# Earlier x1 transposes on the tensor and scalar engines, and preparation of the up and down weights spread over the first pipeline steps

A Trainium2 kernel in raw Bass, reviewed for correctness before it was run.

## The reference

~~~python
import numpy as np
import jax
import jax.numpy as jnp
def _softmax(x, axis=-1):
    return jax.nn.softmax(x, axis=axis)
def _gelu(x):
    return jax.nn.gelu(x, approximate=True)
def _silu(x):
    return jax.nn.silu(x)
def _sigmoid(x):
    return jax.nn.sigmoid(x)
def _layernorm(x, axis=-1, eps=1e-05):
    m = jnp.mean(x, axis=axis, keepdims=True)
    v = jnp.var(x, axis=axis, keepdims=True)
    return (x - m) / jnp.sqrt(v + eps)
def _scatter_add(tgt, idx, src, axis=0):
    return tgt.at[idx].add(src)
def _segment_sum(src, seg, n):
    return jax.ops.segment_sum(src, seg, n)
kernel_name = 'mk_flamingo_gated_d1_seqx_r8_39692e'
def setup_inputs(seed: int=0):
    np.random.seed(seed)
    _w = jnp.asarray
    def _rec_inputs():
        import jax
        import jax.numpy as jnp
        _rk = jax.random.key(seed)
        x = -0.0003929 + 0.9999 * jax.random.normal(jax.random.fold_in(_rk, 1), (32, 64, 512), jnp.float32)
        _lenS = 64 - jax.random.randint(jax.random.fold_in(_rk, 7), (32,), 0, max(1, 64 // 4) + 1, jnp.int32)
        _lenS2 = 64 - jax.random.randint(jax.random.fold_in(_rk, 8), (32,), 0, max(1, 64 // 4) + 1, jnp.int32)
        _ctx_1024P = jax.random.normal(jax.random.fold_in(_rk, 11), (32, 16, 128), jnp.float32)
        _ctx_1024c = jax.random.dirichlet(jax.random.fold_in(_rk, 511), 0.3 * jnp.ones((16,), jnp.float32), (32, 64))
        _ctx_1024t = jnp.einsum('bsk,bkd->bsd', _ctx_1024c, _ctx_1024P)
        _ctx_1024t = _ctx_1024t * jax.lax.rsqrt(jnp.mean(jnp.square(_ctx_1024t)) + 1e-12) * 0.953939
        ctx_1024 = -1.39393e-06 + 0.999914 * (_ctx_1024t + 0.3 * jax.random.normal(jax.random.fold_in(_rk, 611), (32, 64, 128), jnp.float32))
        _g = jax.random.normal(jax.random.fold_in(_rk, 9001), (2, 1), jnp.float32)
        _g = jnp.sign(_g) * jnp.maximum(jnp.abs(_g), 1.0) + (_g == 0) * 1.0
        g_xattn = _g[0]
        g_ffn = _g[1]
        return (x, ctx_1024, g_xattn, g_ffn)
    x, ctx_1024, g_xattn, g_ffn = _rec_inputs()
    def _L0_xattn_setup():
        import jax, jax.numpy as jnp
        import numpy as np
        import math
        DIM_V = 64
        key = jax.random.key(seed)
        k1, k2, k3, k4, k5, k6 = jax.random.split(key, 6)
        B, C, N, M = (8, DIM_V, 512, 128)
        pcd_up = jax.random.normal(k1, (B, C, N), dtype=jnp.float32)
        pcd_down = jax.random.normal(k2, (B, C, M), dtype=jnp.float32)
        s = 1.0 / math.sqrt(C)
        Wq = jax.random.normal(k3, (C, C), dtype=jnp.float32) * s
        Wk = jax.random.normal(k4, (C, C), dtype=jnp.float32) * s
        Wv = jax.random.normal(k5, (C, C), dtype=jnp.float32) * s
        Wskip = jax.random.normal(k6, (C, C), dtype=jnp.float32) * s
        return {'pcd_up': pcd_up, 'pcd_down': pcd_down, 'Wq': Wq, 'Wk': Wk, 'Wv': Wv, 'Wskip': Wskip}
    _L0_xattn_all = _L0_xattn_setup()
    _L0_xattn_in = {k: v for k, v in _L0_xattn_all.items() if k in ('Wq', 'Wk', 'Wv', 'Wskip')}
    del _L0_xattn_all
    def _L0_ffn_setup():
        import jax, jax.numpy as jnp
        import numpy as np
        B, L, H, Dh, M = (4, 256, 16, 32, 128)
        D = H * Dh
        key = jax.random.key(seed)
        kx, ku, kd, kp = jax.random.split(key, 4)
        x = jax.random.normal(kx, (B, L, D), dtype=jnp.float32)
        up = jax.random.normal(ku, (H, Dh, M), dtype=jnp.float32)
        down = jax.random.normal(kd, (H, M, Dh), dtype=jnp.float32)
        perm = jax.random.permutation(kp, D)
        return {'x': x, 'up': up, 'down': down, 'perm': perm}
    _L0_ffn_all = _L0_ffn_setup()
    _L0_ffn_in = {k: v for k, v in _L0_ffn_all.items() if k in ('up', 'down', 'perm')}
    del _L0_ffn_all
    return {'x': x, 'ctx_1024': ctx_1024, 'g_xattn': g_xattn, 'g_ffn': g_ffn, 'L0_xattn_Wq': _L0_xattn_in['Wq'], 'L0_xattn_Wk': _L0_xattn_in['Wk'], 'L0_xattn_Wv': _L0_xattn_in['Wv'], 'L0_xattn_Wskip': _L0_xattn_in['Wskip'], 'L0_ffn_up': _L0_ffn_in['up'], 'L0_ffn_down': _L0_ffn_in['down'], 'L0_ffn_perm': _L0_ffn_in['perm']}
def reference(x, ctx_1024, g_xattn, g_ffn, L0_xattn_Wq, L0_xattn_Wk, L0_xattn_Wv, L0_xattn_Wskip, L0_ffn_up, L0_ffn_down, L0_ffn_perm):
    import jax
    import jax.numpy as jnp
    def _L0_xattn_ref(pcd_up, pcd_down, Wq, Wk, Wv, Wskip):
        import jax, jax.numpy as jnp
        import numpy as np
        import math
        DIM_V = 64
        q = jnp.einsum('oc,bcn->bon', Wq, pcd_up)
        k = jnp.einsum('oc,bcm->bom', Wk, pcd_down)
        v = jnp.einsum('oc,bcm->bom', Wv, pcd_down)
        C = q.shape[1]
        scale = jnp.sqrt(jnp.asarray(C, dtype=q.dtype))
        energy = jnp.einsum('bcn,bcm->bnm', q, k) / scale
        attention = jax.nn.softmax(energy, axis=-1)
        x = jnp.einsum('bnm,bcm->bcn', attention, v)
        skip = jnp.einsum('oc,bcn->bon', Wskip, pcd_up)
        return skip + x
    def _L0_ffn_ref(x, up, down, perm):
        import jax, jax.numpy as jnp
        import numpy as np
        B, L, H, Dh, M = (4, 256, 16, 32, 128)
        D = H * Dh
        b, l, Dm = x.shape
        h, d = (up.shape[0], up.shape[1])
        unperm = jnp.argsort(perm)
        t = x.reshape(b * l, Dm)
        t = t[:, perm]
        t = t.reshape(b * l, h, d)
        t = jnp.einsum('bhd,hdm->bhm', t, up)
        t = jax.nn.gelu(t, approximate=False)
        t = jnp.einsum('bhm,hmd->bhd', t, down)
        t = t.reshape(b * l, h * d)
        t = t[:, unperm]
        out = t.reshape(b, l, Dm)
        return out
    x = x + jnp.tanh(g_xattn[0]) * _L0_xattn_ref(_layernorm(x, axis=-1), ctx_1024, L0_xattn_Wq, L0_xattn_Wk, L0_xattn_Wv, L0_xattn_Wskip)
    x = x + jnp.tanh(g_ffn[0]) * _L0_ffn_ref(_layernorm(x, axis=-1), L0_ffn_up, L0_ffn_down, L0_ffn_perm)
    return x
_drawn_inputs = setup_inputs
def setup_inputs(seed=0):
    import zlib
    import numpy as np
    out = dict(_drawn_inputs(seed))
    spreads = {}
    factors = {}
    for name, (base, spread) in spreads.items():
        noise = np.random.default_rng([zlib.crc32(name.encode()), seed]).standard_normal(out[name].shape)
        drawn = base * np.exp(spread * noise) if base else spread * noise
        out[name] = jnp.asarray(drawn.astype(out[name].dtype))
    for name, factor in factors.items():
        out[name] = (out[name] * factor).astype(out[name].dtype)
    return out
~~~

## The kernel before

This version passed the check below.

~~~python
from contextlib import ExitStack
import concourse.bass as bass
from concourse import mybir
from concourse.alu_op_type import AluOpType as ALU
ACT = mybir.ActivationFunctionType
AX = mybir.AxisListType
F32 = mybir.dt.float32
F32R = mybir.dt.float32r
I32 = mybir.dt.int32
U32 = mybir.dt.uint32
EPS = 1e-5
def build_block(nc, x_head, x_rest, ctx, perm, gates, wq, wk, wv_t, wskip_t, up, down, out):
    P = 128
    N, HEAD_ROWS = x_head.shape
    ROWS = HEAD_ROWS + x_rest.shape[1]
    M = ctx.shape[1]
    C = wq.shape[0]
    HEADS, DH, MH = up.shape
    NT = N // P
    PAIRS = ROWS // P
    CH = 512
    CHUNKS = ROWS // CH
    PPC = CH // P
    HPT = P // DH
    UNIT = 2 * 2 * M
    UNSTAGED = 5
    SCALE = 1.0 / float(C) ** 0.5
    es = ExitStack()
    def sb(name, shape, dt=F32):
        return es.enter_context(nc.sbuf_tensor(name, shape, dt))
    def sem(name):
        return es.enter_context(nc.semaphore(name))
    with es:
        xt = sb("xt", [P, NT, ROWS])
        x_rows = sb("x_rows", [P, PAIRS, N])
        stack = sb("stack", [P, 2 * NT, ROWS], F32R)
        x_stage = [sb(f"x_stage{s}", [P, NT, P]) for s in range(2)]
        ctx_stage = [sb(f"ctx_stage{s}", [P, M]) for s in range(2)]
        xn = [sb(f"xn{s}", [P, N]) for s in range(2)]
        x1 = [sb(f"x1_{s}", [P, N]) for s in range(2)]
        xn2 = [sb(f"xn2_{s}", [P, N]) for s in range(2)]
        kq = [sb(f"kq{s}", [P, 2, M]) for s in range(2)]
        vt = [sb(f"vt{s}", [P, 2, C]) for s in range(2)]
        probs = [sb(f"probs{h}", [P, 4, M]) for h in range(2)]
        pn = [[sb(f"pn{s}_{h}", [P, 4, M]) for h in range(2)] for s in range(2)]
        probs_t = [sb(f"probs_t{s}", [P, 2, NT, P]) for s in range(2)]
        high = [sb(f"high{s}", [P, NT, P], F32R) for s in range(2)]
        low = [sb(f"low{s}", [P, NT, P], F32R) for s in range(2)]
        neg_max = [sb(f"neg_max{h}", [P, 4]) for h in range(2)]
        sums = [sb(f"sums{h}", [P, 4]) for h in range(2)]
        inv_sum = [sb(f"inv_sum{h}", [P, 4]) for h in range(2)]
        bn1 = sb("bn1", [P, 6])
        bn2 = sb("bn2", [P, 6])
        stats1 = [sb(f"stats1_{s}", [P, 2]) for s in range(2)]
        stats2 = [sb(f"stats2_{s}", [P, 2]) for s in range(2)]
        var1 = sb("var1", [P, 1])
        var2 = sb("var2", [P, 1])
        rstd1 = [sb(f"rstd1_{s}", [P, 1]) for s in range(2)]
        rstd2 = [sb(f"rstd2_{s}", [P, 1]) for s in range(2)]
        minus_half = sb("minus_half", [P, 1])
        minus_one = sb("minus_one", [P, 1])
        eps = sb("eps", [P, 1])
        neg_mean2 = [sb(f"neg_mean2_{s}", [P, 1]) for s in range(2)]
        ident = sb("ident", [P, P])
        perm_sb = sb("perm_sb", [P, NT], I32)
        out_index = sb("out_index", [P, CHUNKS, NT], I32)
        gates_sb = sb("gates_sb", [P, 2])
        tanh_g = sb("tanh_g", [P, 2])
        wq_sb = sb("wq_sb", [C, C])
        wk_sb = sb("wk_sb", [C, 2, C])
        wkq = sb("wkq", [P, 2, C])
        wv_raw = sb("wv_raw", [P, 2, C])
        wv_sb = sb("wv_sb", [P, 2 * C])
        ws_raw = sb("ws_raw", [P, 2, C])
        ws_sb = sb("ws_sb", [P, 2 * C])
        up_raw = sb("up_raw", [P, HEADS, MH])
        up_high = sb("up_high", [P, HEADS, MH], F32R)
        up_low = sb("up_low", [P, HEADS, MH], F32R)
        down_sb = sb("down_sb", [P, HEADS, DH])
        x_flat = x_rows[:, :, :].rearrange("p a n -> p (a n)")
        hidden = [x_flat[:, g * CH:(g + 1) * CH] for g in range(2 * HPT)]
        result = [x_flat[:, (2 * HPT + g) * CH:(2 * HPT + g + 1) * CH] for g in range(4)]
        bank = [es.enter_context(nc.psum_tensor(f"bank{b}", [P, 512], F32)) for b in range(8)]
        score_bank = bank[0:2]
        probs_t_bank = bank[2:4]
        x1_bank, x_bank, kqv_bank, xn2_bank = bank[4:8]
        up_bank = bank[0:4]
        down_bank = [x1_bank, x_bank]
        s_perm = sem("perm_loaded")
        s_wkq = sem("wkq_loaded")
        s_gates = sem("gates_loaded")
        s_wvs = sem("wv_wskip_loaded")
        s_up = sem("up_loaded")
        s_down = sem("down_loaded")
        s_zero = sem("dve_zeroed")
        s_ident = sem("identity_made")
        s_half = sem("constants_set")
        s_index = sem("index_made")
        s_tanh = sem("tanh_made")
        s_wkq_mm = sem("wkq_multiplied")
        s_wkq_sb = sem("wkq_ready")
        s_wvs_sb = sem("wv_wskip_ready")
        s_up_high = sem("up_high_ready")
        s_up_low = sem("up_low_ready")
        s_down_sb = sem("down_ready")
        s_head = sem("x_head_gathered")
        s_rest = sem("x_rest_gathered")
        s_xstage = [sem(f"x_staged{s}") for s in range(2)]
        s_cstage = [sem(f"ctx_staged{s}") for s in range(2)]
        s_t0 = sem("x_transposed")
        s_xevac = sem("x_rows_stored")
        s_bn1a = sem("bn1_done")
        s_st1 = sem("stats1_done")
        s_var1 = sem("var1_done")
        s_rstd1 = sem("rstd1_done")
        s_xn = sem("xn_ready")
        s_kqv = sem("kq_v_multiplied")
        s_kq_sb = sem("kq_stored")
        s_vt_sb = sem("v_stored")
        s_score = sem("scores_ready")
        s_max = sem("max_ready")
        s_exp = sem("exp_done")
        s_inv = sem("inv_sum_ready")
        s_pn = sem("probs_normalised")
        s_pt = sem("probs_transposed")
        s_pt_sb = [sem(f"probs_t_stored{h}") for h in range(2)]
        s_skip = sem("skip_done")
        s_att = sem("attention_done")
        s_x1 = sem("x1_ready")
        s_bn2a = sem("bn2_done")
        s_st2 = sem("stats2_done")
        s_var2 = sem("var2_done")
        s_neg = sem("neg_mean2_ready")
        s_rstd2 = sem("rstd2_ready")
        s_xn2 = sem("xn2_ready")
        s_x1t = sem("x1_transposed")
        s_x1t_sb = sem("x1_t_stored")
        s_xn2t = sem("xn2_transposed")
        s_high = sem("high_ready")
        s_low = sem("low_ready")
        s_stack = [sem(f"stacked{s}") for s in range(2)]
        s_upmm = sem("up_multiplied")
        s_gelu = sem("gelu_done")
        s_downmm = sem("down_multiplied")
        s_res = sem("result_ready")
        s_out = [sem(f"result_stored{g}") for g in range(4)]
        block = es.enter_context(nc.Block())
        def pipeline(engine, step):
            for i in range(-1, 4):
                step(i, i % 2)
            with engine.Fori(2, PAIRS // 2 - 1) as k:
                for s in range(2):
                    step(2 * k + s, s)
            for i in range(PAIRS - 2, PAIRS + 3):
                step(i, i % 2)
        def has(q):
            return not isinstance(q, int) or 0 <= q < PAIRS
        def past(q, least):
            return not isinstance(q, int) or q >= least
        def pair_rows(q):
            return bass.ds(q * P, P)
        def staged(q, s, first=0):
            return 8 * (q - s - first) + 16
        def store_probs_t(engine, copy, q, s, h):
            if has(q):
                engine.wait_ge(s_pt, 2 * q + h + 1)
                if past(q, 2):
                    engine.wait_ge(s_att, q - 1)
                copy(probs_t[s][:, :, 2 * h:2 * h + 2, :].rearrange("m b t n -> m b (t n)"),
                     probs_t_bank[h][:, :].rearrange("m (b n) -> m b n", b=2)).then_inc(s_pt_sb[h], 1)
        @block.sync
        def _(sp):
            sp.dma_start(perm_sb[:, :], perm).then_inc(s_perm, 16)
            sp.dma_start(wq_sb[:, :], wq).then_inc(s_wkq, 16)
            sp.dma_start(gates_sb[:, :], gates.to_broadcast([P, 2])).then_inc(s_gates, 16)
            def stage(q, s):
                if has(q):
                    if past(q, UNSTAGED):
                        if past(q, UNSTAGED + 2):
                            sp.wait_ge(s_t0, q - 1)
                        sp.wait_ge(s_rest, 16 * NT)
                        sp.dma_start(x_stage[s][:, :, :], xt[:, :, pair_rows(q)]).then_inc(s_xstage[s], 16)
                    if past(q, 2):
                        sp.wait_ge(s_kqv, q - 1)
                    sp.dma_start(ctx_stage[s][:, :], ctx[pair_rows(q), :]).then_inc(s_cstage[s], 16)
            def step(i, s):
                if isinstance(i, int) and i == -1:
                    stage(0, 0)
                    for b in range(2):
                        half = slice(b * C, (b + 1) * C)
                        sp.dma_start(wv_raw[half, b, :], wv_t).then_inc(s_wvs, 16)
                        sp.dma_start(ws_raw[half, b, :], wskip_t).then_inc(s_wvs, 16)
                    stage(1, 1)
                    sp.wait_ge(s_zero, 1)
                    for b in range(2):
                        for r in range(2):
                            rows = slice(b * 2 * DH + r * DH, b * 2 * DH + (r + 1) * DH)
                            sp.dma_start(up_raw[rows, r::2, :], up[r::2, :, :].rearrange("h d m -> d h m"))\
                              .then_inc(s_up, 16)
                    sp.dma_start(down_sb[:, :, :], down.rearrange("h m d -> m h d")).then_inc(s_down, 16)
                    return
                stage(i + 2, s)
                if has(i - 3):
                    q = i - 3
                    sp.wait_ge(s_low, q + 1)
                    lo, hi = slice(0, 2 * DH), slice(2 * DH, P)
                    for dst, src, first in ((lo, (high, lo), 0), (hi, (low, lo), 0),
                                            (lo, (high, hi), 1), (hi, (low, hi), 1)):
                        part, rows = src
                        sp.dma_start(stack[dst, first::2, pair_rows(q)].bitcast(F32),
                                     part[1 - s][rows, :, :].bitcast(F32)).then_inc(s_stack[1 - s], 16)
            pipeline(sp, step)
        @block.gpsimd
        def _(pool):
            pool.memset(ident[:, :], 0.0).then_inc(s_ident, 1)
            pool.memset(minus_half[:, :], -0.5).then_inc(s_half, 1)
            pool.memset(minus_one[:, :], -1.0).then_inc(s_half, 1)
            pool.memset(eps[:, :], EPS).then_inc(s_half, 1)
            pool.wait_ge(s_ident, 1)
            pool.affine_select(out=ident[:, :], in_=ident[:, :], compare_op=ALU.not_equal, fill=1.0,
                               base=0, pattern=[[-1, P]], channel_multiplier=1).then_inc(s_ident, 1)
            pool.wait_ge(s_perm, 16)
            for t in range(NT):
                pool.indirect_dma_start(
                    xt[:, t, 0:HEAD_ROWS], None, x_head,
                    bass.IndirectOffsetOnAxis(ap=perm_sb[:, t:t + 1].bitcast(U32), axis=0)).then_inc(s_head, 16)
            for t in range(NT):
                pool.indirect_dma_start(
                    xt[:, t, HEAD_ROWS:ROWS], None, x_rest,
                    bass.IndirectOffsetOnAxis(ap=perm_sb[:, t:t + 1].bitcast(U32), axis=0)).then_inc(s_rest, 16)
            pool.wait_ge(s_half, 3)
            def rstd(var, stats, to, done_var, done, q):
                pool.tensor_tensor(var[:, :], stats[:, 1:2], eps[:, :], ALU.add).then_inc(done_var, 1)
                pool.wait_ge(done_var, q + 1)
                pool.tensor_tensor(to[:, :], var[:, :], minus_half[:, :], ALU.pow).then_inc(done, 1)
            def normalise(q, s, h):
                if has(q):
                    pool.wait_ge(s_inv, 2 * q + h + 1)
                    if past(q, 2):
                        pool.wait_ge(s_pt, 2 * q + h - 3)
                    pool.tensor_tensor(pn[s][h][:, :, :], probs[h][:, :, :],
                                       inv_sum[h][:, :].unsqueeze(2).to_broadcast([P, 4, M]),
                                       ALU.mult).then_inc(s_pn, 1)
            def step(i, s):
                if has(i - 2):
                    q = i - 2
                    pool.wait_ge(s_st2, q + 1)
                    if past(q, 2):
                        pool.wait_ge(s_xn2t, q - 1)
                    pool.tensor_tensor(neg_mean2[s][:, :], stats2[s][:, 0:1], minus_one[:, :], ALU.mult).then_inc(s_neg, 1)
                    rstd(var2, stats2[s], rstd2[s], s_var2, s_rstd2, q)
                    pool.wait_ge(s_half, 3)
                    pool.wait_ge(s_rstd2, q + 1)
                    pool.wait_ge(s_neg, q + 1)
                    pool.tensor_scalar(xn2[s][:, :], x1[s][:, :], neg_mean2[s][:, 0:1], rstd2[s][:, 0:1],
                                       ALU.add, ALU.mult).then_inc(s_xn2, 1)
                if has(i + 1):
                    q, o = i + 1, 1 - s
                    pool.wait_ge(s_st1, q + 1)
                    rstd(var1, stats1[o], rstd1[o], s_var1, s_rstd1, q)
                normalise(i, s, 0)
                normalise(i, s, 1)
            pipeline(pool, step)
            pool.wait_ge(s_index, CHUNKS)
            for c in range(CHUNKS):
                for t in range(NT):
                    tile = c * NT + t
                    pool.wait_ge(s_res, tile + 1)
                    pool.indirect_dma_start(
                        out, bass.IndirectOffsetOnAxis(ap=out_index[:, c, t:t + 1].bitcast(U32), axis=0),
                        result[tile % 4], None).then_inc(s_out[tile % 4], 16)
            for g in range(4):
                pool.wait_ge(s_out[g], 16 * CHUNKS * NT // 4)
        @block.tensor
        def _(pe):
            pe.wait_ge(s_ident, 2)
            pe.wait_ge(s_wkq, 48)
            pe.matmul(kqv_bank[:, 0:C], wk_sb[:, :, :].rearrange("o b c -> o (b c)"), wq_sb[:, :],
                      start=True, stop=True).then_inc(s_wkq_mm, 1)
            def transposes(to, of, cols=P):
                for t in range(NT):
                    last = pe.transpose(to[:, t * P:(t + 1) * P], of(t), ident[:, :])
                return last
            def scores(q, s, h):
                if has(q):
                    if h == 0:
                        if not past(q, 1):
                            pe.wait_ge(s_zero, 1)
                        pe.wait_ge(s_xn, q + 1)
                        pe.wait_ge(s_kq_sb, 2 * q + 2)
                    if past(q, 1):
                        pe.wait_ge(s_exp, 2 * q + h - 1)
                    for j in range(2):
                        t = 2 * h + j
                        last = pe.matmul(score_bank[h][:, j * 2 * M:(j + 1) * 2 * M], xn[s][:, t * P:(t + 1) * P],
                                         kq[s][:, :, :].rearrange("c b m -> c (b m)"), start=True, stop=True)
                    last.then_inc(s_score, 1)
            def probs_transposes(q, s, h):
                if has(q):
                    pe.wait_ge(s_pn, 2 * q + h + 1)
                    if past(q, 1):
                        pe.wait_ge(s_pt_sb[h], q)
                    for j in range(2):
                        for b in range(2):
                            at = (2 * b + j) * P
                            last = pe.transpose(probs_t_bank[h][:, at:at + P], pn[s][h][:, 2 * j + b, :], ident[:, :])
                    last.then_inc(s_pt, 1)
            def step(i, s):
                o = 1 - s
                scores(i, s, 0)
                if has(i + 1):
                    q = i + 1
                    if past(q, 4):
                        pe.wait_ge(s_x1t_sb, q - 3)
                    elif past(q, 1):
                        pe.wait_ge(s_xevac, q)
                    if past(q, UNSTAGED):
                        pe.wait_ge(s_xstage[o], staged(q, 1 - o, UNSTAGED))
                        transposes(x_bank, lambda t: x_stage[o][:, t, :]).then_inc(s_t0, 1)
                    else:
                        pe.wait_ge(s_head if q < PPC else s_rest, 16 * NT)
                        transposes(x_bank, lambda t: xt[:, t, q * P:(q + 1) * P]).then_inc(s_t0, 1)
                probs_transposes(i - 1, o, 0)
                probs_transposes(i - 1, o, 1)
                scores(i, s, 1)
                if has(i - 1):
                    if past(i - 1, 1):
                        pe.wait_ge(s_x1, i - 1)
                    pe.matmul(x1_bank[:, :], ws_sb[:, :], xn[o][:, :], start=True, stop=False,
                              skip_group_check=True).then_inc(s_skip, 1)
                if has(i - 2):
                    q = i - 2
                    pe.wait_ge(s_x1, q + 1)
                    if has(q + 3):
                        pe.wait_ge(s_xevac, q + 4)
                    else:
                        pe.wait_ge(s_x1t_sb, q)
                    transposes(x_bank, lambda t: x1[s][:, t * P:(t + 1) * P]).then_inc(s_x1t, 1)
                if has(i + 1):
                    q = i + 1
                    pe.wait_ge(s_cstage[o], staged(q, o))
                    if past(q, 1):
                        pe.wait_ge(s_kq_sb, 2 * q)
                        pe.wait_ge(s_vt_sb, q)
                    else:
                        pe.wait_ge(s_wkq_sb, 2)
                        pe.wait_ge(s_wvs_sb, 2)
                    pe.matmul(kqv_bank[:, 0:M], wkq[:, :, :].rearrange("c b e -> c (b e)"), ctx_stage[o][:, :],
                              start=True, stop=True)
                    pe.matmul(kqv_bank[:, M:M + 2 * C], ctx_stage[o][:, :], wv_sb[:, :],
                              start=True, stop=True).then_inc(s_kqv, 1)
                if has(i - 1):
                    q = i - 1
                    pe.wait_ge(s_vt_sb, q + 1)
                    pe.wait_ge(s_pt_sb[0], q + 1)
                    pe.wait_ge(s_pt_sb[1], q + 1)
                    for b in range(2):
                        last = pe.matmul(x1_bank[b * C:(b + 1) * C, :], vt[o][:, b, :],
                                         probs_t[o][:, b, :, :].rearrange("m t n -> m (t n)"),
                                         start=False, stop=True, skip_group_check=True)
                    last.then_inc(s_att, 1)
                if has(i - 2):
                    q = i - 2
                    pe.wait_ge(s_xn2, q + 1)
                    if past(q, 1):
                        pe.wait_ge(s_low, q)
                    transposes(xn2_bank, lambda t: xn2[s][:, t * P:(t + 1) * P]).then_inc(s_xn2t, 1)
            pipeline(pe, step)
            def up_tile(c, t):
                for h in range(t * HPT, (t + 1) * HPT):
                    if not isinstance(c, int) or c > 0 or h >= 4:
                        pe.wait_ge(s_gelu, c * HEADS + h - 3)
                    part = 2 * t + (h % HPT) // 2
                    for w, first in ((up_high, True), (up_low, False)):
                        last = pe.matmul(up_bank[h % 4][:, :], w[:, h, :], stack[:, part, bass.ds(c * CH, CH)],
                                         start=first, stop=not first)
                    last.then_inc(s_upmm, 1)
            def down_tile(c, t):
                pe.wait_ge(s_gelu, c * HEADS + (t + 1) * HPT)
                if not isinstance(c, int) or c > 0 or t >= 2:
                    pe.wait_ge(s_res, c * NT + t - 1)
                for g in range(HPT):
                    h = t * HPT + g
                    last = pe.matmul(down_bank[t % 2][g * DH:(g + 1) * DH, :], down_sb[:, h, :], hidden[h % (2 * HPT)],
                                     start=True, stop=True, skip_group_check=True)
                last.then_inc(s_downmm, 1)
            def chunk(c, last):
                for t in range(NT):
                    if t + 1 < NT:
                        up_tile(c, t + 1)
                    elif not last:
                        stacked(c + 1)
                        up_tile(c + 1, 0)
                    down_tile(c, t)
            def stacked(c):
                for s in range(2):
                    pe.wait_ge(s_stack[s], (c + 1) * (PPC // 2 * 4 * 16))
            pe.wait_ge(s_exp, 2 * PAIRS)
            pe.wait_ge(s_pt_sb[0], PAIRS)
            pe.wait_ge(s_pt_sb[1], PAIRS)
            pe.wait_ge(s_up_high, 1)
            pe.wait_ge(s_up_low, 1)
            stacked(0)
            up_tile(0, 0)
            pe.wait_ge(s_x1, PAIRS)
            pe.wait_ge(s_x1t_sb, PAIRS)
            pe.wait_ge(s_down_sb, 1)
            chunk(0, False)
            with pe.Fori(1, CHUNKS - 1) as c:
                chunk(c, False)
            chunk(CHUNKS - 1, True)
        @block.scalar
        def _(act):
            for b in range(2):
                act.dma_start(wk_sb[:, b, :], wk).then_inc(s_wkq, 16)
            act.wait_ge(s_gates, 16)
            act.activation(tanh_g[:, :], gates_sb[:, :], ACT.Tanh).then_inc(s_tanh, 1)
            act.wait_ge(s_wkq_mm, 1)
            act.activation(wkq[0:C, 0, :], kqv_bank[0:C, 0:C], ACT.Copy, scale=SCALE).then_inc(s_wkq_sb, 1)
            act.activation(wkq[C:P, 1, :], kqv_bank[C:P, 0:C], ACT.Copy, scale=SCALE).then_inc(s_wkq_sb, 1)
            def exps(q, h):
                if has(q):
                    act.wait_ge(s_max, 2 * q + h + 1)
                    if past(q, 1):
                        act.wait_ge(s_pn, 2 * q + h - 1)
                    for g in range(4):
                        last = act.activation(probs[h][:, g, :], score_bank[h][:, g * M:(g + 1) * M], ACT.Exp,
                                              bias=neg_max[h][:, g:g + 1], accum_out=sums[h][:, g:g + 1])
                    last.then_inc(s_exp, 1)
            def step(i, s):
                o = 1 - s
                if has(i + 1):
                    act.wait_ge(s_t0, i + 2)
                    act.activation(x_rows[:, bass.ds(i + 1, 1), :],
                                   x_bank[:, :].rearrange("p (a n) -> p a n", a=1), ACT.Copy).then_inc(s_xevac, 1)
                exps(i, 0)
                store_probs_t(act, act.copy, i - 1, o, 1)
                if has(i + 1):
                    q = i + 1
                    act.wait_ge(s_kqv, q + 1)
                    if past(q, 2):
                        act.wait_ge(s_score, 2 * q - 2)
                    for b in range(2):
                        half = slice(b * C, (b + 1) * C)
                        act.activation(kq[o][half, b, :], kqv_bank[half, 0:M], ACT.Copy).then_inc(s_kq_sb, 1)
                exps(i, 1)
                if has(i - 2):
                    q = i - 2
                    act.wait_ge(s_x1t, q + 1)
                    act.activation(xt[:, :, pair_rows(q)], x_bank[:, :].rearrange("p (t r) -> p t r", t=NT),
                                   ACT.Copy).then_inc(s_x1t_sb, 1)
                if has(i + 1):
                    q = i + 1
                    if past(q, 2):
                        act.wait_ge(s_att, q - 1)
                    act.activation(vt[o][:, :, :].rearrange("m b c -> m (b c)"), kqv_bank[:, M:M + 2 * C], ACT.Copy)\
                       .then_inc(s_vt_sb, 1)
                if isinstance(i, int) and i == 0:
                    act.wait_ge(s_up, 64)
                    act.activation(up_high[:, :, :], up_raw[:, :, :], ACT.Copy).then_inc(s_up_high, 1)
                if has(i - 2):
                    q = i - 2
                    act.wait_ge(s_xn2t, q + 1)
                    if past(q, 2):
                        act.wait_ge(s_stack[s], 32 * (q - s))
                    act.activation(high[s][:, :, :], xn2_bank[:, :].rearrange("p (t r) -> p t r", t=NT),
                                   ACT.Copy).then_inc(s_high, 1)
            pipeline(act, step)
            act.wait_ge(s_x1, PAIRS)
            def gelus(c):
                for h in range(HEADS):
                    act.wait_ge(s_upmm, c * HEADS + h + 1)
                    if not isinstance(c, int) or h >= 2 * HPT:
                        act.wait_ge(s_downmm, c * NT + h // HPT - 1)
                    act.activation(hidden[h % (2 * HPT)], up_bank[h % 4][:, :], ACT.Gelu).then_inc(s_gelu, 1)
            gelus(0)
            with act.Fori(1, CHUNKS) as c:
                gelus(c)
        @block.vector
        def _(dve):
            dve.memset(kq[0][0:C, 1, :], 0.0)
            dve.memset(kq[0][C:P, 0, :], 0.0)
            dve.memset(kq[1][0:C, 1, :], 0.0)
            dve.memset(kq[1][C:P, 0, :], 0.0)
            for w in (wkq, wv_raw, ws_raw):
                dve.memset(w[0:C, 1, :], 0.0)
                dve.memset(w[C:P, 0, :], 0.0)
            dve.memset(up_raw[:, :, :], 0.0).then_inc(s_zero, 1)
            dve.wait_ge(s_zero, 1)
            dve.wait_ge(s_tanh, 1)
            dve.wait_ge(s_wvs, 64)
            for to, w in ((wv_sb, wv_raw), (ws_sb, ws_raw)):
                dve.tensor_scalar(to[:, :], w[:, :, :].rearrange("p b c -> p (b c)"), tanh_g[:, 0:1], None, ALU.mult)\
                   .then_inc(s_wvs_sb, 1)
            def maxima(q, h):
                if has(q):
                    dve.wait_ge(s_score, 2 * q + h + 1)
                    dve.tensor_reduce(neg_max[h][:, :], score_bank[h][:, :].rearrange("n (g m) -> n g m", g=4),
                                      AX.X, ALU.max, negate=True).then_inc(s_max, 1)
            def inverses(q, h):
                if has(q):
                    dve.wait_ge(s_exp, 2 * q + h + 1)
                    dve.reciprocal(inv_sum[h][:, :], sums[h][:, :]).then_inc(s_inv, 1)
            def aggregate(bn, stats, done_bn, done, q):
                dve.wait_ge(s_zero, 1)
                dve.wait_ge(done_bn, q + 1)
                dve.bn_aggr(stats[:, :], bn[:, :]).then_inc(done, 1)
            def step(i, s):
                o = 1 - s
                if has(i - 2):
                    dve.wait_ge(s_x1, i - 1)
                    if past(i - 2, 1):
                        dve.wait_ge(s_st2, i - 2)
                    dve.bn_stats(bn2[:, :], x1[s][:, :]).then_inc(s_bn2a, 1)
                maxima(i, 0)
                if has(i - 2):
                    aggregate(bn2, stats2[s], s_bn2a, s_st2, i - 2)
                if has(i + 1):
                    q = i + 1
                    dve.wait_ge(s_xevac, q + 1)
                    if past(q, 1):
                        dve.wait_ge(s_st1, q)
                    if past(q, 2):
                        dve.wait_ge(s_xn, q - 1)
                    dve.bn_stats(bn1[:, :], x_rows[:, bass.ds(q, 1), :]).then_inc(s_bn1a, 1)
                store_probs_t(dve, dve.tensor_copy, i - 1, o, 0)
                if has(i + 1):
                    aggregate(bn1, stats1[o], s_bn1a, s_st1, q)
                maxima(i, 1)
                inverses(i, 0)
                if has(i - 3):
                    q = i - 3
                    dve.wait_ge(s_high, q + 1)
                    dve.tensor_tensor(low[o][:, :, :], xn2_bank[:, :].rearrange("p (t r) -> p t r", t=NT),
                                      high[o][:, :, :].bitcast(F32), ALU.subtract).then_inc(s_low, 1)
                if has(i + 1):
                    q = i + 1
                    dve.wait_ge(s_rstd1, q + 1)
                    if past(q, 2):
                        dve.wait_ge(s_skip, q - 1)
                    dve.tensor_scalar(xn[o][:, :].rearrange("p (a n) -> p a n", a=1), x_rows[:, bass.ds(q, 1), :],
                                      stats1[o][:, 0:1], rstd1[o][:, 0:1], ALU.subtract, ALU.mult).then_inc(s_xn, 1)
                inverses(i, 1)
                if has(i - 1):
                    q = i - 1
                    dve.wait_ge(s_att, q + 1)
                    if past(q, 2):
                        dve.wait_ge(s_x1t, q - 1)
                        dve.wait_ge(s_xn2, q - 1)
                    dve.tensor_tensor(x1[o][:, :].rearrange("p (a n) -> p a n", a=1), x_rows[:, bass.ds(q, 1), :],
                                      x1_bank[:, :].rearrange("p (a n) -> p a n", a=1), ALU.add).then_inc(s_x1, 1)
                if isinstance(i, int) and i == 0:
                    dve.wait_ge(s_up_high, 1)
                    dve.tensor_tensor(up_low[:, :, :], up_raw[:, :, :], up_high[:, :, :].bitcast(F32), ALU.subtract)\
                       .then_inc(s_up_low, 1)
                    dve.wait_ge(s_down, 16)
                    dve.tensor_scalar(down_sb[:, :, :], down_sb[:, :, :], tanh_g[:, 1:2], None, ALU.mult)\
                       .then_inc(s_down_sb, 1)
                    for c in range(CHUNKS):
                        dve.tensor_scalar(out_index[:, c, :], perm_sb[:, :], float(c * N), None, ALU.add)\
                           .then_inc(s_index, 1)
            pipeline(dve, step)
            def results(c):
                for t in range(NT):
                    tile = c * NT + t
                    dve.wait_ge(s_downmm, tile + 1)
                    if not isinstance(c, int):
                        dve.wait_ge(s_out[t % 4], 16 * c)
                    dve.tensor_tensor(result[t % 4].rearrange("p (a r) -> p a r", a=1),
                                      down_bank[t % 2][:, :].rearrange("p (a r) -> p a r", a=1),
                                      xt[:, t:t + 1, bass.ds(c * CH, CH)], ALU.add).then_inc(s_res, 1)
            dve.wait_ge(s_x1t_sb, PAIRS)
            results(0)
            with dve.Fori(1, CHUNKS) as c:
                results(c)
def kernel(x, ctx_1024, g_xattn, g_ffn, L0_xattn_Wq, L0_xattn_Wk, L0_xattn_Wv, L0_xattn_Wskip,
           L0_ffn_up, L0_ffn_down, L0_ffn_perm):
    import numpy as np
    from concourse import bacc
    from concourse.bass_utils import run_bass_kernel_spmd
    batches, channels, n = x.shape
    rows = batches * channels
    head = 512
    xt = np.asarray(x).reshape(rows, n).T
    ins = {
        "x_head": xt[:, :head],
        "x_rest": xt[:, head:],
        "ctx": np.asarray(ctx_1024).reshape(rows, -1),
        "perm": np.asarray(L0_ffn_perm).astype(np.int32).reshape(n // 128, 128).T,
        "gates": np.concatenate([np.asarray(g_xattn), np.asarray(g_ffn)]).reshape(1, 2),
        "wq": L0_xattn_Wq,
        "wk": L0_xattn_Wk,
        "wv_t": np.asarray(L0_xattn_Wv).T,
        "wskip_t": np.asarray(L0_xattn_Wskip).T,
        "up": L0_ffn_up,
        "down": L0_ffn_down,
    }
    nc = bacc.Bacc("TRN2", target_bir_lowering=False, num_devices=1)
    arrays, args = {}, {}
    for name, a in ins.items():
        a = np.ascontiguousarray(a)
        arrays[f"in_{name}"] = a
        args[name] = nc.dram_tensor(f"in_{name}", a.shape, mybir.dt.from_np(a.dtype), kind="ExternalInput").ap()
    chunk = 512
    out = nc.dram_tensor("out_0", (rows // chunk * n, chunk), F32, kind="ExternalOutput").ap()
    build_block(nc, out=out, **args)
    r = run_bass_kernel_spmd(nc, [arrays], core_ids=[0])
    y = r.results[0]["out_0"].reshape(rows // chunk, n, chunk)
    return np.ascontiguousarray(y.transpose(0, 2, 1)).reshape(batches, channels, n)
~~~

## The change

The change moves the transposes of x1 ahead of the second half of the scores on the tensor engine. The matching store into `xt` moves ahead of the key store and the second exponentials on the scalar engine, so `x_bank` is free sooner for the next pair. The split of the up weights into `up_high` and `up_low` is cut into `UP_PARTS = 4` slices of four heads, one for each of steps 0 to 3, so that no single step carries a long weight instruction. The scaling of `down_sb` and the making of `out_index` move to step 1.

~~~diff
--- before.py
+++ after.py
@@ -23,8 +23,9 @@
     PPC = CH // P
     HPT = P // DH
     UNIT = 2 * 2 * M
     UNSTAGED = 5
+    UP_PARTS = 4
     SCALE = 1.0 / float(C) ** 0.5
     es = ExitStack()
     def sb(name, shape, dt=F32):
         return es.enter_context(nc.sbuf_tensor(name, shape, dt))
@@ -321,22 +322,22 @@
                         pe.wait_ge(s_head if q < PPC else s_rest, 16 * NT)
                         transposes(x_bank, lambda t: xt[:, t, q * P:(q + 1) * P]).then_inc(s_t0, 1)
                 probs_transposes(i - 1, o, 0)
                 probs_transposes(i - 1, o, 1)
-                scores(i, s, 1)
-                if has(i - 1):
-                    if past(i - 1, 1):
-                        pe.wait_ge(s_x1, i - 1)
-                    pe.matmul(x1_bank[:, :], ws_sb[:, :], xn[o][:, :], start=True, stop=False,
-                              skip_group_check=True).then_inc(s_skip, 1)
                 if has(i - 2):
                     q = i - 2
                     pe.wait_ge(s_x1, q + 1)
                     if has(q + 3):
                         pe.wait_ge(s_xevac, q + 4)
                     else:
                         pe.wait_ge(s_x1t_sb, q)
                     transposes(x_bank, lambda t: x1[s][:, t * P:(t + 1) * P]).then_inc(s_x1t, 1)
+                scores(i, s, 1)
+                if has(i - 1):
+                    if past(i - 1, 1):
+                        pe.wait_ge(s_x1, i - 1)
+                    pe.matmul(x1_bank[:, :], ws_sb[:, :], xn[o][:, :], start=True, stop=False,
+                              skip_group_check=True).then_inc(s_skip, 1)
                 if has(i + 1):
                     q = i + 1
                     pe.wait_ge(s_cstage[o], staged(q, o))
                     if past(q, 1):
@@ -397,10 +398,10 @@
                     pe.wait_ge(s_stack[s], (c + 1) * (PPC // 2 * 4 * 16))
             pe.wait_ge(s_exp, 2 * PAIRS)
             pe.wait_ge(s_pt_sb[0], PAIRS)
             pe.wait_ge(s_pt_sb[1], PAIRS)
-            pe.wait_ge(s_up_high, 1)
-            pe.wait_ge(s_up_low, 1)
+            pe.wait_ge(s_up_high, UP_PARTS)
+            pe.wait_ge(s_up_low, UP_PARTS)
             stacked(0)
             up_tile(0, 0)
             pe.wait_ge(s_x1, PAIRS)
             pe.wait_ge(s_x1t_sb, PAIRS)
@@ -434,8 +435,13 @@
                     act.activation(x_rows[:, bass.ds(i + 1, 1), :],
                                    x_bank[:, :].rearrange("p (a n) -> p a n", a=1), ACT.Copy).then_inc(s_xevac, 1)
                 exps(i, 0)
                 store_probs_t(act, act.copy, i - 1, o, 1)
+                if has(i - 2):
+                    q = i - 2
+                    act.wait_ge(s_x1t, q + 1)
+                    act.activation(xt[:, :, pair_rows(q)], x_bank[:, :].rearrange("p (t r) -> p t r", t=NT),
+                                   ACT.Copy).then_inc(s_x1t_sb, 1)
                 if has(i + 1):
                     q = i + 1
                     act.wait_ge(s_kqv, q + 1)
                     if past(q, 2):
@@ -443,22 +449,18 @@
                     for b in range(2):
                         half = slice(b * C, (b + 1) * C)
                         act.activation(kq[o][half, b, :], kqv_bank[half, 0:M], ACT.Copy).then_inc(s_kq_sb, 1)
                 exps(i, 1)
-                if has(i - 2):
-                    q = i - 2
-                    act.wait_ge(s_x1t, q + 1)
-                    act.activation(xt[:, :, pair_rows(q)], x_bank[:, :].rearrange("p (t r) -> p t r", t=NT),
-                                   ACT.Copy).then_inc(s_x1t_sb, 1)
                 if has(i + 1):
                     q = i + 1
                     if past(q, 2):
                         act.wait_ge(s_att, q - 1)
                     act.activation(vt[o][:, :, :].rearrange("m b c -> m (b c)"), kqv_bank[:, M:M + 2 * C], ACT.Copy)\
                        .then_inc(s_vt_sb, 1)
-                if isinstance(i, int) and i == 0:
+                if isinstance(i, int) and 0 <= i < UP_PARTS:
+                    part = slice(i * HEADS // UP_PARTS, (i + 1) * HEADS // UP_PARTS)
                     act.wait_ge(s_up, 64)
-                    act.activation(up_high[:, :, :], up_raw[:, :, :], ACT.Copy).then_inc(s_up_high, 1)
+                    act.activation(up_high[:, part, :], up_raw[:, part, :], ACT.Copy).then_inc(s_up_high, 1)
                 if has(i - 2):
                     q = i - 2
                     act.wait_ge(s_xn2t, q + 1)
                     if past(q, 2):
@@ -548,12 +550,14 @@
                         dve.wait_ge(s_x1t, q - 1)
                         dve.wait_ge(s_xn2, q - 1)
                     dve.tensor_tensor(x1[o][:, :].rearrange("p (a n) -> p a n", a=1), x_rows[:, bass.ds(q, 1), :],
                                       x1_bank[:, :].rearrange("p (a n) -> p a n", a=1), ALU.add).then_inc(s_x1, 1)
-                if isinstance(i, int) and i == 0:
-                    dve.wait_ge(s_up_high, 1)
-                    dve.tensor_tensor(up_low[:, :, :], up_raw[:, :, :], up_high[:, :, :].bitcast(F32), ALU.subtract)\
-                       .then_inc(s_up_low, 1)
+                if isinstance(i, int) and 0 <= i < UP_PARTS:
+                    part = slice(i * HEADS // UP_PARTS, (i + 1) * HEADS // UP_PARTS)
+                    dve.wait_ge(s_up_high, i + 1)
+                    dve.tensor_tensor(up_low[:, part, :], up_raw[:, part, :], up_high[:, part, :].bitcast(F32),
+                                      ALU.subtract).then_inc(s_up_low, 1)
+                if isinstance(i, int) and i == 1:
                     dve.wait_ge(s_down, 16)
                     dve.tensor_scalar(down_sb[:, :, :], down_sb[:, :, :], tanh_g[:, 1:2], None, ALU.mult)\
                        .then_inc(s_down_sb, 1)
                     for c in range(CHUNKS):
~~~

## The check

The check is the build for the chip, then a run in the instruction-level simulator with its race detector on. The run must end, and the outputs must be finite and agree with the reference within bounds. The ways it can end:

A. it passes
B. a data race: two accesses to the same memory (SBUF, PSUM or DRAM) that nothing orders, a PSUM bank conflict among them
C. a semaphore race: a wait that different increments can meet, or an increment or clear that is not ordered with a wait and can change what the wait sees
D. deadlock or hang: instructions wait on each other for ever, whether the build finds the cycle, the simulator stops, or the run times out
E. NaN or inf turns up in an output or on the way
F. wrong values: finite, but they differ from the reference by more than the check allows
G. a read of memory that was never written or still holds another tile's data, or an access out of bounds
H. the build refuses the kernel: no space, an operand or instruction that the hardware rules do not allow, or a check of the builder such as low-precision accumulation
I. the chip stops the program with an error

## The review, before the run

Sizes: `PAIRS` is 16. `pipeline` unrolls i = -1..3, loops i = 4..13 and unrolls i = 14..18.

**`x_bank`, the place that deserves the least trust.** It has two uses per step.
- PE writes x(i+1), and ACT copies it at the head of its step i (`s_xevac`).
- PE then writes x1 pair i-2 after `pe.wait_ge(s_xevac, q + 4)`, which is count i+2 and so includes pair i+1.
- ACT empties it after `act.wait_ge(s_x1t, q + 1)`.
- The next x transposes, pair i+2, wait for `s_x1t_sb` at q-3 = i-1, which is exactly pairs 0..i-2.
- Start: q = 4 at i = 3 waits for 1, the store of pair 0 in step 2. q = 3 at i = 2 waits for `s_xevac` 3, before any x1 transpose exists.
- Tail: i = 15 gives q = 13, and `has(16)` is false, so the wait is `s_x1t_sb` 13, pairs 0..12. This is right.

**Deadlock from the new order.** `scores(i, s, 1)` now sits behind `s_x1` ≥ i-1 and `s_xevac` ≥ i+2.
- x1(i-2) is made at the end of DVE step i-1. It needs `s_att` i-1 (PE step i-1), `s_x1t` i-3 (PE step i-2) and `s_xn2` i-3. None of these lies in PE step i.
- `s_xevac` i+2 is the first ACT work of step i. It needs ACT step i-1 finished, whose last wait is `s_xn2t` for pair i-3, the last PE work of step i-1.
- On ACT, the x1 store now precedes `kq` and `exps(i, 1)`. It needs the PE x1 transposes, which follow the probability transposes of i-1. Those need `s_pn` 2i and `s_pt_sb` i-1, all from step i-1.
- `kq(i+1)` needs `s_kqv` i+2. PE reaches it after `scores(i, s, 1)`, which needs `s_exp` 2i from ACT step i-1. No cycle exists.

**Ordering that the old positions gave for free.**
- `s_x1t_sb` no longer implies that `exps(i, 1)` and the `kq` store are done. Every consumer has its own wait: scores wait for `s_kq_sb` 2q+2 and `s_exp` 2q+h-1. The kqv matmuls wait for `s_kq_sb` 2q and `s_vt_sb` q.
- `s_x1t` no longer implies that the skip matmul is done. The `xn` rewrite waits for `s_skip`, and `vt` waits for `s_att`.

**`x1_bank`.** The skip matmul keeps `start=True` and the attention matmuls accumulate afterwards. The moved transposes write another bank, so the written-bits are untouched. The skip matmul still waits for x1(i-2) through `s_x1`.

**`x1` slots.** PE reads `x1[s]` for i-2, which has the same parity. The overwrite waits for `s_x1t` q-1 and `s_xn2` q-1.

**`xt`.** Pair q is overwritten at ACT step q+2. Its reader was the x transpose of step q-1, or the `x_stage` DMA before that transpose. The chain to x1(q) orders both.

**Weight slices.** `i * HEADS // UP_PARTS` gives 0:4, 4:8, 8:12 and 12:16, so all 16 heads are covered.
- ACT and DVE each increment four times, and PE waits for `UP_PARTS` on both semaphores.
- DVE waits for `s_up_high` i+1, the same slice.
- The ACT slice of step i waits on attention i-1 and on scores i, never on DVE work after `up_low`.
- `isinstance(i, int)` keeps the slices out of the loop body, and steps 0..3 are all unrolled. Every slice waits for `s_up` 64, four DMAs of 16.

**`down_sb` and `out_index`.** They are made once, at i = 1. PE waits for `s_down_sb` 1 and Pool for `s_index` `CHUNKS`, both after the pipeline. The DVE read of `perm_sb` is ordered through the gather, PE, ACT and `s_xevac`.

**FFN hand-over.** Waits for `s_exp` 32, `s_pt_sb` 16, `s_x1` 16 and `s_x1t_sb` 16 still guard the reused banks.

**Build and numerics.** Slices start at partition 0, keep dtypes and are contiguous. The arithmetic per element is unchanged, and `part` and `q` are rebound before each use.

Chances: A 0.93, B 0.02, C 0.01, D 0.02, E 0.003, F 0.01, G 0.003, H 0.003, I 0.001.

Forecast: A

## The result

The version passed the check.

## Which parts matter

Each of these was run through the same check:

- the change without its part at lines 325 to 330 (from `scores(i, s, 1)`) of the kernel before: failed with a data race ("PsumBankConflict: PSUM bank conflict (core 0): DVE READ(bank1) and the earlier PE WRITE(bank1) both use PSUM bank 1, partitions 0-31, and nothing orders them: the earlier instruction is PE instruction #17 and engine DVE is only synchronized with PE instructions through #15. Two engines may not access one 2048-byte PSUM bank within the same 32-partition quadrant at the same time, reads included and whether or not their bytes overlap (here partitions 0-127 on PE and 0-127 on DVE): the bank is one single-ported RAM per partition and the hardware does not ar")
- the change without its part at lines 339 to 402 (from `if has(i + 1):`) of the kernel before: deadlocked ("DeadlockException: Deadlock detected! / simulate(): machine quiescent with 31 timeline(s) still parked — deadlock: /   core 0 I-1289: parked on DeviceAcquire { device: Engine { engine: Activation, component: WAIT_STAGE }, role: OTHER, parts: DeviceParts { mask: 65535, mode: 0 } }")
- the change without its part at lines 458 to 555 (from `if isinstance(i, int) and i == 0:`) of the kernel before: deadlocked ("DeadlockException: Deadlock detected! / simulate(): machine quiescent with 17 timeline(s) still parked — deadlock: /   core 0 I-1599: parked on SemWait { wait: SyncWait { sync_type: semaphore, id: 157, ant_name: Some("up_multiplied"), wait_mode: sem_ge_imm, wait_value: Some(1), wait_reg: None }, receive_overhead_ns: 8 }")

## Why

The verdict for the whole version is the pass. Each run with a part left out applies only some pieces of the diff, so the line numbers show what it tested.

**Each matmul group is issued once per step.** Lines 325 to 330 of the kernel before are the old `scores(i, s, 1)` and the skip matmul. Leaving that part out keeps them while the moved copy is added, so both groups are issued twice.

- `s_score` then rises three times for pair 0. DVE's wait for the second half, `dve.wait_ge(s_score, 2 * q + h + 1)`, is met at 2 by the first copy, and the second copy writes `bank[1]` under DVE's read.
- Counting PE matmuls and transposes from 1: one weight product, then four transposes and two kqv matmuls in step -1, make 7. Step 0 has scores h=0 as 8 and 9, transposes as 10 to 13, the first h=1 copy as 14 and 15, and the second as 16 and 17.
- The tool names PE instruction #17 and says DVE is "only synchronized with PE instructions through #15". That fits exactly.

**The moved lines must reappear.** Lines 339 to 402 hold the re-insertion and the two `UP_PARTS` waits. Without that part, `scores(i, s, 1)` and the skip matmul are never issued.

- In DVE's step 0, `maxima(i, 1)` waits for `s_score` 2 and stands before the `xn` write for pair 1.
- The next PE increment of `s_score` is in `scores(1, s, 0)` in step 1, which stands after `pe.wait_ge(s_xn, q + 1)`, that is 2. Each side waits for the other.
- The printed line names only the Activation engine's `WAIT_STAGE`, so this cycle is read from the code.

**Weight slices against their waits.** Lines 458 to 555 hold both slice blocks. Without them, `s_up_high` reaches 1 while PE waits for `UP_PARTS`.

- On PE, `pe.wait_ge(s_up_high, UP_PARTS)` stands before `up_tile(0, 0)`, the first work to raise `s_upmm`.
- On ACT, the first wait of `gelus(0)` is for `s_upmm` 1. The tool shows "up_multiplied" with `wait_value: Some(1)`. ACT waits for PE, and PE waits for increments that no code makes.
- In the full version, steps 0 to 3 are all unrolled and make four increments on each semaphore.
- `UP_PARTS = 5` would hang the same way, since i = 4 is a loop variable and fails `isinstance(i, int)` (not run).
- A DVE wait fixed at 1 instead of `i + 1` would leave slices 1 to 3 unordered (not run).
- Scaling `down_sb` inside the slice block would multiply it by the gate four times (not run).

**`x_bank`, the real subject of the move.** PE writes x of pair i+1, ACT copies it, and PE writes x1 of pair i-2 after `pe.wait_ge(s_xevac, q + 4)`, count i+2. ACT stores that into `xt`. The next x transposes wait for `s_x1t_sb` at `q - 3`, which is i-1 in step i+1 and covers pairs 0 to i-2. Waiting at `q + 3` for `s_xevac` would let x1 overwrite x before ACT copied it (not run).

**The new order makes no cycle.** In step i, the x1 transposes need x1 of pair i-2, made in DVE's step i-1, and the x copy at the head of ACT's step i. Neither follows `scores(i, s, 1)` of the same step on PE. On ACT, the store now stands before the `kq` copy and `exps(i, 1)`. The transposes it awaits need neither.

**Not settled.** No run keeps the old PE order alone, moves only one of PE and ACT, or restores whole-tensor weight preparation with its matching waits. All three failures come from half-applied edits. They show that the paired pieces must agree; they do not test the new order separately. No timing is shown.

## On a chip

The Trainium skill's "PSUM — Partial Sum Buffer" states that two engines on one bank and 32-partition quadrant at once raise an error on the chip. The passing run had the race detector on, but it covers this one simulated program. The accuracy of the table-based exp, tanh and Gelu on silicon, and whether the reordering saves any time, rest on nothing shown.

## The review in hindsight

The forecast was right, and the pass bears it out. One step was loose: the review calls `s_xn2t` the last wait of ACT's step i-1, but from pair 2 on `act.wait_ge(s_stack[s], 32 * (q - s))` follows it. That wait is for the stacking DMAs of the pair two earlier, issued in SP's step i-2, so the finding of no cycle stands. Two steps decided it. The first was counting `x_bank` turn by turn, including the start (q = 3 and 4) and the tail at i = 15, where `has(16)` is false and the wait changes to `s_x1t_sb` 13. The second was asking what the old positions of the x1 store and the skip matmul had ordered for free, then naming an explicit wait for each consumer: `s_kq_sb`, `s_exp`, `s_skip` and `s_att`.

Its line "ACT and DVE each increment four times, and PE waits for `UP_PARTS` on both semaphores" is the agreement that the third run breaks, with the hang the counts predict.

It did not say outright that `scores(i, s, 1)` and the skip matmul are issued exactly once per step after the move. The first two runs turn on that. It is visible in the diff, so the omission did no harm.

## What to carry to other kernels

When a block that increments a semaphore is moved, check that it appears exactly once afterwards. Issued twice, its first copy met the reader's wait while the second copy had still to write, which gave a PSUM bank conflict; left out, its waiters never woke.

When one increment is split into several, change every waiter's count in the same edit and count the unrolled steps that really run the slices. A waiter at 4 with one increment hung here, and the printed line named a semaphore further downstream.
